# A change to a kernel

A Trainium2 kernel in Tile for eight cores. Each change is traced through the code before it is run; then its result is given, and at the end why.

## The inputs

From the reference program:

~~~python
kernel_name = 'mk_prb_d1_jaxref_r8_79b53e'
~~~

The reference program's inputs, by name, type and shape, before any split over the cores:

~~~text
L0_attn_x: bfloat16 [8, 256, 128]
L0_attn_norm_g: bfloat16 [128]
L0_attn_norm_b: bfloat16 [128]
L0_attn_Wq: bfloat16 [128, 1024]
L0_attn_Wkv: bfloat16 [128, 2048]
L0_attn_q_scale: bfloat16 [64]
L0_attn_k_scale: bfloat16 [64]
L0_attn_null_kv: bfloat16 [16, 4, 64]
L0_attn_Wout: bfloat16 [1024, 128]
L0_ffn_sg_w: bfloat16 [256, 128]
L0_ffn_su_w: bfloat16 [256, 128]
L0_ffn_sd_w: bfloat16 [128, 256]
L0_ffn_router_w: bfloat16 [8, 128]
L0_ffn_routing_bias: bfloat16 [8]
L0_ffn_wg: bfloat16 [8, 256, 128]
L0_ffn_wu: bfloat16 [8, 256, 128]
L0_ffn_wd: bfloat16 [8, 128, 256]
~~~

## The kernel

This version passes the check below.

~~~python
import math
import concourse.tile as tile
from concourse import bass, mybir
from concourse.kernels.custom_comms.mesh import tile_mesh_allgather_device
F32 = mybir.dt.float32
BF16 = mybir.dt.bfloat16
U16 = mybir.dt.uint16
ALU = mybir.AluOpType
ACT = mybir.ActivationFunctionType
AX = mybir.AxisListType
H, DH = 16, 64
EPS = 1e-5
def input_shard_spec():
    return {"L0_attn_x": (("core_a", "core_b", "hbm"), None, None)}
def _slopes():
    start = 2.0 ** (-(2.0 ** (-(math.log2(H) - 3))))
    return [start * start**i for i in range(H)]
ET = mybir.EngineType
ORDERED = {ET.PE, ET.Activation, ET.DVE, ET.Pool, ET.SP}
CEN = (64.0, 165.0)
def kernel(tc, ins, outs):
    nc = tc.nc
    out = outs[0]
    x = ins["L0_attn_x"]
    sl = _slopes()
    dram_w = nc.dram_tensor("w_rows", [16, 128], BF16)
    with (
        tc.sbuf_pool(name="const", bufs=1) as cp,
        tc.sbuf_pool(name="work", bufs=1) as wp,
        tc.sbuf_pool(name="rot", bufs=3) as rp,
        tc.psum_pool(name="ps", bufs=8) as ps,
        nc.allow_low_precision("bf16 operands for the tensor engine"),
        tc.manual_schedule(engines=ORDERED),
    ):
        def P(shape=(128, 512), dt=F32):
            return ps.tile(list(shape), dt, name="p", tag="p")
        x_sb = wp.tile([128, 2, 128], BF16, name="x_sb")
        nc.sync.dma_start(out=x_sb[:], in_=x[0].rearrange("(t p) d -> p t d", p=128))
        nc.scalar.preload_act_table_set("natural_log_exp_and_others")
        rw = wp.tile([8, 128], BF16, name="rw")
        nc.scalar.dma_start(out=rw[:], in_=ins["L0_ffn_router_w"][:, :])
        gb = wp.tile([128, 2], BF16, name="gb")
        nc.scalar.dma_start(out=gb[:, 0:1], in_=ins["L0_attn_norm_g"][:].unsqueeze(1))
        nc.scalar.dma_start(out=gb[:, 1:2], in_=ins["L0_attn_norm_b"][:].unsqueeze(1))
        wq = wp.tile([128, 1024], BF16, name="wq")
        wk = wp.tile([128, 1024], BF16, name="wk")
        wv = wp.tile([128, 1024], BF16, name="wv")
        nc.sync.dma_start(out=wq[:], in_=ins["L0_attn_Wq"][:, :])
        nc.sync.dma_start(out=wk[:], in_=ins["L0_attn_Wkv"][:, 0:1024])
        nc.sync.dma_start(out=wv[:], in_=ins["L0_attn_Wkv"][:, 1024:2048])
        qks = wp.tile([64, 2], BF16, name="qks")
        wgT = wp.tile([128, 1, 2304], BF16, name="wgT")
        wuT = wp.tile([128, 1, 2304], BF16, name="wuT")
        wdT = wp.tile([128, 2, 1152], BF16, name="wdT")
        wo = wp.tile([128, 8, 128], BF16, name="wo")
        for dst, wname, sname in ((wgT, "L0_ffn_wg", "L0_ffn_sg_w"), (wuT, "L0_ffn_wu", "L0_ffn_su_w")):
            nc.sync.dma_start_transpose(dst[:, :, 0:256], ins[sname][:, :])
            nc.sync.dma_start_transpose(dst[:, :, 256:2304], ins[wname].rearrange("e i h -> (e i) h"))
        zz = cp.tile([128, 512], BF16, name="zz")
        nc.vector.memset(zz[:], 0.0)
        idb = cp.tile([128, 128], BF16, name="idb")
        nc.gpsimd.affine_select(
            out=idb[:], in_=zz[:, 0:128], compare_op=ALU.not_equal, fill=1.0, base=0,
            pattern=[[-1, 128]], channel_multiplier=1,
        )
        def warm(n):
            pz = P()
            for _ in range(n):
                nc.tensor.matmul(pz[:], zz[:, 0:128], zz[:], start=True, stop=True)
        warm(4)
        one = cp.tile([128, 128], BF16, name="one")
        nc.vector.memset(one[:], 1.0)
        ones = cp.tile([128, 4, 32], BF16, name="ones")
        nc.vector.memset(ones[:], 0.0)
        for jj in range(4):
            for a in range(2):
                nc.vector.memset(ones[a * 64 : (a + 1) * 64, jj, 2 * jj + a : 2 * jj + a + 1], 1.0)
        ind = cp.tile([128, 4, 8], BF16, name="ind")
        nc.gpsimd.affine_select(out=ind[:], in_=zz[:, 0:32].rearrange("p (b r) -> p b r", b=4),
                                compare_op=ALU.not_equal, fill=2.0**8, base=0,
                                pattern=[[-32, 4], [-1, 8]], channel_multiplier=1)
        sel = cp.tile([128, 4, 8, 64], BF16, name="sel")
        nc.vector.tensor_copy(sel[:], ind[:].unsqueeze(3).to_broadcast([128, 4, 8, 64]))
        slo = cp.tile([128, 16], F32, name="slo")
        hid = cp.tile([128, 16], F32, name="hid")
        nc.gpsimd.iota(hid[:], pattern=[[1, 16]], base=1, channel_multiplier=0, allow_small_or_imprecise_dtypes=True)
        nc.scalar.activation(slo[:], hid[:], ACT.Exp, scale=math.log(sl[0]))
        pos = cp.tile([128, 4], F32, name="pos")
        for v, off in enumerate((-CEN[0], -CEN[1], 128.0 - CEN[1])):
            nc.gpsimd.iota(pos[:, v : v + 1], pattern=[[0, 1]], base=int(off), channel_multiplier=1,
                           allow_small_or_imprecise_dtypes=True)
        nc.vector.memset(pos[:, 3:4], CEN[0] - CEN[1])
        io = cp.tile([128, 8], F32, name="io")
        nc.gpsimd.iota(io[:], pattern=[[1, 8]], base=0, channel_multiplier=0, allow_small_or_imprecise_dtypes=True)
        pi = wp.tile([128, 2, 4], F32, name="pi")
        for g in range(4):
            nc.gpsimd.iota(pi[32 * g : 32 * (g + 1)], pattern=[[4 * int(CEN[0] - CEN[1]), 2], [-8, 4]],
                           base=-8 - 4 * int(CEN[0]), channel_multiplier=1, allow_small_or_imprecise_dtypes=True)
        rb = wp.tile([128, 8], BF16, name="rb")
        nc.gpsimd.dma_start(out=rb[:], in_=ins["L0_ffn_routing_bias"][:].partition_broadcast(128))
        nul = wp.tile([128, 128], BF16, name="nul")
        nc.gpsimd.memset(nul[:], 0.0)
        nc.gpsimd.dma_start(
            out=nul[0:128:4, :], in_=ins["L0_attn_null_kv"][:, :, :].rearrange("h (n c) d -> (h n) (c d)", n=2)
        )
        for n, nm in enumerate(("L0_attn_q_scale", "L0_attn_k_scale")):
            nc.gpsimd.dma_start(out=qks[:, n : n + 1], in_=ins[nm][:].unsqueeze(1))
        ns = wp.tile([128, 64], F32, name="ns")
        nn = wp.tile([128, 2], F32, name="nn")
        nk = wp.tile([128, 2, 64], BF16, name="nk")
        nkm = cp.tile([128, 2, 32], BF16, name="nkm")
        nkb = wp.tile([128, 4, 2, 32], BF16, name="nkb")
        pm = wp.tile([128, 2, 4], F32, name="pm")
        pq = wp.tile([128, 4], F32, name="pq")
        nva = wp.tile([128, 2, 4, 65], BF16, name="nva")
        pn = wp.tile([128, 256], BF16, name="pn")
        def null_masks_a():
            nc.gpsimd.memset(nkm[:], 1.0)
            for a in range(2):
                q = nkm[a * 64 : (a + 1) * 64]
                for base, s0 in ((-8 * a, 1), (8 * a + 7, -1)):
                    nc.gpsimd.affine_select(out=q, in_=q, compare_op=ALU.is_ge, fill=0.0, base=base,
                                            pattern=[[-16 * s0, 2], [s0, 32]], channel_multiplier=0)
        def null_masks_b():
            for g in range(4):
                b = slice(32 * g, 32 * (g + 1))
                nc.vector.tensor_tensor(pm[b], pi[b],
                                        slo[b, 4 * g : 4 * g + 4].unsqueeze(1).to_broadcast([32, 2, 4]), op=ALU.mult)
            nc.vector.tensor_scalar(pq[:], pi[:, 0, :], -8.0 - 4.0 * CEN[0], None, op0=ALU.is_equal)
            nc.vector.scalar_tensor_tensor(out=pq[:], in0=pi[:, 0, :], scalar=-4.0 - 4.0 * CEN[0], in1=pq[:],
                                           op0=ALU.is_equal, op1=ALU.add)
            nc.scalar.activation(pm[:], pm[:], ACT.Exp, scale=0.25)
        def null_keys_a():
            nc.vector.reduce_sum(nn[:, 0:1], ns[:], axis=AX.X)
            nc.vector.tensor_scalar(nn[:, 0:1], nn[:, 0:1], 1e-24, 2.0**16, op0=ALU.max, op1=ALU.mult)
        def null_keys_b():
            for a in range(2):
                nc.vector.tensor_scalar(nk[:, a, :], nul[:, 0:64], nn[:, 1:2], 2.0**8, op0=ALU.mult, op1=ALU.mult)
            pnk = P((128, 4, 32), BF16)
            nc.tensor.transpose(pnk[:].rearrange("p g c -> p (g c)"), nk[:].rearrange("p a d -> p (a d)"), idb[:])
            nc.vector.tensor_tensor(nkb[:], nkm[:].unsqueeze(1).to_broadcast([128, 4, 2, 32]),
                                    pnk[:].unsqueeze(2).to_broadcast([128, 4, 2, 32]), op=ALU.mult)
        def null_values():
            nc.gpsimd.tensor_tensor(pm[:], pm[:], pq[:].unsqueeze(1).to_broadcast([128, 2, 4]), op=ALU.mult)
            nc.gpsimd.tensor_copy(nva[:, :, :, 64:65], pm[:].unsqueeze(3))
            nc.gpsimd.tensor_tensor(nva[:, :, :, 0:64],
                                    nul[:, 64:128].unsqueeze(1).unsqueeze(1).to_broadcast([128, 2, 4, 64]),
                                    pm[:].unsqueeze(3).to_broadcast([128, 2, 4, 64]), op=ALU.mult)
        pxr = P((128, 2, 256), BF16)
        nc.tensor.transpose(pxr[:, 1, 0:8], rw[:], idb[0:8, 0:8])
        for t in range(2):
            nc.tensor.transpose(pxr[:, 0, t * 128 : (t + 1) * 128], x_sb[:, t, :], idb[:])
        xr = wp.tile([128, 2, 256], BF16, name="xr")
        nc.scalar.copy(xr[:, 0, :], pxr[:, 0, :])
        nc.scalar.copy(xr[:, 1, 0:8], pxr[:, 1, 0:8])
        pl = P((128, 3, 8))
        nc.tensor.matmul(pl[:, 2, :], one[:], xr[:, 1, 0:8], start=True, stop=True)
        for t in range(2):
            nc.tensor.matmul(pl[:, t, :], xr[:, 0, t * 128 : (t + 1) * 128], xr[:, 1, 0:8], start=False, stop=True,
                             skip_group_check=True)
        st = wp.tile([128, 2, 6], F32, name="st")
        mv = wp.tile([128, 2, 2], F32, name="mv")
        for t in range(2):
            nc.vector.bn_stats(st[:, t, :], x_sb[:, t, :])
        for t in range(2):
            nc.vector.bn_aggr(mv[:, t, :], st[:, t, :])
        vv = wp.tile([128, 2, 2], F32, name="vv")
        nc.vector.tensor_scalar(vv[:, 0, :], mv[:, :, 1], 1.0 + EPS, EPS * EPS, op0=ALU.mult, op1=ALU.add)
        nc.vector.tensor_scalar(vv[:, 1, :], mv[:, :, 1], EPS, None, op0=ALU.add)
        nc.scalar.activation(vv[:], vv[:], ACT.Ln)
        arg = cp.tile([128, 4, 16], F32, name="arg")
        nc.vector.tensor_tensor(arg[:], pos[:].unsqueeze(2).to_broadcast([128, 4, 16]),
                                slo[:].unsqueeze(1).to_broadcast([128, 4, 16]), op=ALU.mult)
        av = cp.tile([128, 4, 16], BF16, name="av")
        nc.scalar.activation(av[:], arg[:], ACT.Exp)
        null_masks_b()
        nc.gpsimd.tensor_tensor(ns[:], nul[:, 0:64], nul[:, 0:64], op=ALU.mult)
        null_values()
        qk8 = cp.tile([128, 1], F32, name="qk8")
        for a in range(2):
            nc.gpsimd.tensor_tensor(qk8[64 * a : 64 * a + 64], qks[:, 0:1], qks[:, 1:2], op=ALU.mult)
        nc.gpsimd.tensor_scalar(qk8[:], qk8[:], 8.0, None, op0=ALU.mult)
        null_masks_a()
        rs = wp.tile([128, 2, 2], F32, name="rs")
        nc.scalar.activation(rs[:], vv[:], ACT.Exp, scale=-0.5)
        gbf = wp.tile([128, 2], F32, name="gbf")
        nc.scalar.copy(gbf[:], gb[:])
        xqn = wp.tile([128, 2, 2, 128], BF16, name="xqn")
        xqT = wp.tile([128, 256], BF16, name="xqT")
        xnT = wp.tile([128, 256], BF16, name="xnT")
        pt = [P((128, 256), BF16) for _ in range(2)]
        for c in range(2):
            for t in range(2):
                nc.vector.tensor_scalar(xqn[:, c, t, :], x_sb[:, t, :], mv[:, t, 0:1], rs[:, c, t : t + 1],
                                        op0=ALU.subtract, op1=ALU.mult)
        for c in range(2):
            for t in range(2):
                nc.tensor.transpose(pt[c][:, t * 128 : (t + 1) * 128], xqn[:, c, t, :], idb[:])
        nc.scalar.copy(xnT[:], pt[1][:])
        nc.vector.tensor_scalar(xqT[:], pt[0][:], gbf[:, 0:1], gbf[:, 1:2], op0=ALU.mult, op1=ALU.add)
        rsum = wp.tile([128, 8], F32, name="rsum")
        nl = wp.tile([128, 2, 8], F32, name="nl")
        nc.vector.tensor_copy(rsum[:], pl[:, 2, :])
        for t in range(2):
            nc.vector.scalar_tensor_tensor(out=nl[:, t, :], in0=rsum[:], scalar=mv[:, t, 0:1], in1=pl[:, t, :],
                                           op0=ALU.mult, op1=ALU.subtract)
        for t in range(2):
            nc.vector.scalar_tensor_tensor(out=nl[:, t, :], in0=nl[:, t, :], scalar=rs[:, 1, t : t + 1], in1=rb[:],
                                           op0=ALU.mult, op1=ALU.subtract)
        prob = wp.tile([128, 2, 8], F32, name="prob")
        mx = wp.tile([128, 2, 8], F32, name="mx")
        mi = wp.tile([128, 2, 8], U16, name="mi")
        mf = wp.tile([128, 2, 2], F32, name="mf")
        sm = wp.tile([128, 2], F32, name="sm")
        tp = wp.tile([128, 2, 2], F32, name="tp")
        wr = wp.tile([128, 2, 2, 8], F32, name="wr")
        wt = wp.tile([128, 2, 8], BF16, name="wt")
        wrow = wp.tile([16, 128], BF16, name="wrow")
        wb = wp.tile([128, 2, 8, 128], BF16, name="wb")
        def router_a():
            nc.scalar.activation(nl[:], nl[:], ACT.Exp)
        def router_b():
            nc.vector.tensor_scalar(nl[:], nl[:], 1.0, None, op0=ALU.add)
            nc.vector.reciprocal(prob[:], nl[:])
        def router_b2():
            for t in range(2):
                nc.vector.max(mx[:, t, :], prob[:, t, :])
            for t in range(2):
                nc.vector.max_index(mi[:, t, :], mx[:, t, :], prob[:, t, :])
        def router_c():
            nc.gpsimd.tensor_tensor(sm[:], mx[:, :, 0], mx[:, :, 1], op=ALU.add)
            nc.gpsimd.tensor_copy(mf[:], mi[:, :, 0:2])
            nc.vector.reciprocal(sm[:], sm[:])
        def router_d():
            nc.gpsimd.tensor_tensor(tp[:], mx[:, :, 0:2], sm[:].unsqueeze(2).to_broadcast([128, 2, 2]), op=ALU.mult)
            for t in range(2):
                for k in range(2):
                    nc.gpsimd.tensor_scalar(wr[:, t, k, :], io[:], mf[:, t, k : k + 1], tp[:, t, k : k + 1],
                                            op0=ALU.is_equal, op1=ALU.mult)
            nc.gpsimd.tensor_tensor(wt[:], wr[:, :, 0, :], wr[:, :, 1, :], op=ALU.add)
        def router_e():
            pw = P((16, 128), BF16)
            nc.tensor.transpose(pw[:], wt[:].rearrange("p t e -> p (t e)"), idb[:])
            return pw
        def router_f(pw):
            nc.scalar.copy(wrow[:], pw[:])
            nc.sync.dma_start(out=dram_w[:, :], in_=wrow[:])
            nc.sync.dma_start(out=wb[:].rearrange("p t e n -> p (t e n)"),
                              in_=dram_w[:, :].rearrange("a b -> (a b)").partition_broadcast(128))
            nc.sync.dma_start_transpose(wdT[:, :, 0:128], ins["L0_ffn_sd_w"][:, :])
            nc.sync.dma_start_transpose(wdT[:, :, 128:1152], ins["L0_ffn_wd"].rearrange("e h i -> (e h) i"))
            nc.sync.dma_start(out=wo[:], in_=ins["L0_attn_Wout"].rearrange("(j p) d -> p j d", p=128))
        xw = wp.tile([128, 8, 256], BF16, name="xw")
        def weigh(e0, e1, eng):
            eng.tensor_tensor(
                xw[:, e0:e1, :].rearrange("p e (t n) -> p e t n", t=2),
                wb[:, :, e0:e1, :].rearrange("p t e n -> p e t n"),
                xnT[:].rearrange("p (t n) -> p t n", t=2).unsqueeze(1).to_broadcast([128, e1 - e0, 2, 128]),
                op=ALU.mult,
            )
        raw = {n: wp.tile([128, 8, 256], BF16, name=n + "raw") for n in "qk"}
        hat = {n: wp.tile([128, 8, 256], BF16, name=n + "hat") for n in "qk"}
        sqs = {n: wp.tile([128, 8, 256], BF16, name=n + "sq") for n in "qk"}
        qh, kh = hat["q"], hat["k"]
        def project(g):
            out_p = []
            for w, src in ((wq, xqT), (wk, xnT)):
                p = P((128, 2, 256))
                for j in (2 * g, 2 * g + 1):
                    nc.tensor.matmul(p[:, j % 2, :], w[:, j * 128 : (j + 1) * 128], src[:], start=True, stop=True)
                out_p.append(p)
            return out_p
        def evac(g, n, p):
            nc.scalar.copy(raw[n][:, 2 * g : 2 * g + 2, :], p[:])
        def square(g, n, eng):
            s = slice(2 * g, 2 * g + 2)
            if eng is nc.scalar:
                eng.activation(sqs[n][:, s, :], raw[n][:, s, :], ACT.Square)
                return
            eng.tensor_tensor(sqs[n][:, s, :], raw[n][:, s, :], raw[n][:, s, :], op=ALU.mult)
        rr = {}
        BATCH = ((0, 1), (2, 3), (4, 5, 6, 7))
        def norms(k):
            n2 = P((128, 128))
            pairs = BATCH[k]
            for j in pairs:
                for n in range(2):
                    for th in range(2):
                        b = 32 * (2 * n + th)
                        nc.tensor.matmul(n2[b : b + 32, :], ones[:, j - pairs[0], :],
                                         sqs["qk"[n]][:, j, th * 128 : (th + 1) * 128],
                                         start=(j == pairs[0]), stop=(j == pairs[-1]), skip_group_check=True,
                                         tile_position=(0, b))
            return n2
        def norm_clamp(k, n2):
            c = wp.tile([128, 128], F32, name=f"n2_{k}")
            nc.vector.tensor_scalar(c[:], n2[:], 1e-24, 2.0**16, op0=ALU.max, op1=ALU.mult)
            return c
        def norm_root(k, c):
            nc.scalar.activation(c[:], c[:], ACT.Ln)
            r = wp.tile([128, 128], BF16, name=f"r_{k}")
            nc.scalar.activation(r[:], c[:], ACT.Exp, scale=-0.5)
            rr[k] = r
        def spread(g, n):
            k = min(g, 2)
            p = P((128, 2, 256))
            for j in (2 * g, 2 * g + 1):
                jj = j - BATCH[k][0]
                for th in range(2):
                    nc.tensor.matmul(p[:, j % 2, th * 128 : (th + 1) * 128],
                                     sel[:, 2 * n + th, 2 * jj : 2 * jj + 2, :].rearrange("p a d -> p (a d)"),
                                     rr[k][:], start=True, stop=True)
            return p
        def scale(g, n, p):
            s = slice(2 * g, 2 * g + 2)
            if n == 0:
                nc.vector.scalar_tensor_tensor(out=qh[:, s, :], in0=raw["q"][:, s, :], scalar=qk8[:], in1=p[:],
                                               op0=ALU.mult, op1=ALU.mult)
            else:
                nc.vector.tensor_tensor(kh[:, s, :], raw["k"][:, s, :], p[:], op=ALU.mult)
        pr = wp.tile([128, 16, 384], BF16, name="pr")
        def scores(j):
            pp = [P(), P()]
            for c, k0, q0 in ((0, 0, 0), (256, 128, 128)):
                for a in range(2):
                    r = slice(a * 64, (a + 1) * 64)
                    nc.tensor.matmul(pp[a][:, c : c + 256 - q0], kh[r, j, k0 : k0 + 128], qh[r, j, q0:256],
                                     start=True, stop=True)
            return pp
        def numer(j, pp):
            for a in range(2):
                nc.scalar.activation(pr[:, 2 * j + a, :], pp[a][:, 0:384], ACT.Exp)
            s = slice(2 * j, 2 * j + 2)
            for c in (0, 256):
                nc.gpsimd.affine_select(out=pr[:, s, c : c + 128], in_=pr[:, s, c : c + 128],
                                        compare_op=ALU.is_ge, fill=0.0, base=0, pattern=[[0, 2], [1, 128]],
                                        channel_multiplier=-1)
        va = wp.tile([128, 3, 16, 65], BF16, name="va")
        def value_mm(kt, c):
            p = P((128, 8, 64))
            nc.tensor.matmul(p[:], xnT[:, kt * 128 : (kt + 1) * 128], wv[:, c * 512 : (c + 1) * 512],
                             start=True, stop=True)
            return p
        def value_ev(kt, c, p):
            s = slice(c * 8, (c + 1) * 8)
            nc.vector.tensor_tensor(va[:, 2 * kt, s, 0:64], p[:],
                                    av[:, 2 * kt, s].unsqueeze(2).to_broadcast([128, 8, 64]), op=ALU.mult)
        def nulls(half):
            p = P((128, 256))
            for jj in range(2):
                for g in (2 * half, 2 * half + 1):
                    nc.tensor.matmul(p[32 * g : 32 * (g + 1), :], nkb[:, g, jj, :], qh[:, 2 * g + jj, :],
                                     start=(jj == 0), stop=(jj == 1), skip_group_check=True,
                                     tile_position=(0, 32 * g))
            r = slice(64 * half, 64 * half + 64)
            nc.scalar.activation(pn[r], p[r], ACT.Exp)
        ob = wp.tile([128, 2, 16, 64], BF16, name="ob")
        def attend(g):
            h0, n = 4 * g, 4
            res = [P((128, n, 65)), P((128, n, 65))]
            for qt in range(2):
                nc.tensor.matmul(res[qt][:], pn[32 * g : 32 * g + 32, qt * 128 : (qt + 1) * 128],
                                 nva[32 * g : 32 * g + 32, qt], start=True, stop=False, skip_group_check=True,
                                 tile_position=(32 * g, 0))
            for qt in range(2):
                po = res[qt]
                blocks = [(0, 0)] if qt == 0 else [(1, 128), (2, 256)]
                for h in range(h0, h0 + n):
                    for v, c in blocks:
                        nc.tensor.matmul(po[:, h - h0, :], pr[:, h, c : c + 128], va[:, v, h, :], start=False,
                                         stop=(v, c) == blocks[-1], skip_group_check=True)
            return res
        def normalise(g, res):
            h0, n = 4 * g, 4
            rl = rp.tile([128, 2, 4], F32, name="rl")
            for qt in range(2):
                nc.vector.reciprocal(rl[:, qt, :], res[qt][:, :, 64])
            for qt in range(2):
                nc.vector.tensor_tensor(ob[:, qt, h0 : h0 + n, :], res[qt][:, :, 0:64],
                                        rl[:, qt, :].unsqueeze(2).to_broadcast([128, n, 64]), op=ALU.mult)
        hh = wp.tile([128, 9, 2, 256], BF16, name="hh")
        pf = {}
        def up(e):
            pg = P((128, 2, 256))
            pu = P((128, 2, 256))
            for i in range(2):
                c = slice(e * 256 + i * 128, e * 256 + (i + 1) * 128)
                nc.tensor.matmul(pg[:, i, :], wgT[:, 0, c], xnT[:], start=True, stop=True)
            for i in range(2):
                c = slice(e * 256 + i * 128, e * 256 + (i + 1) * 128)
                nc.tensor.matmul(pu[:, i, :], wuT[:, 0, c], xnT[:] if e == 0 else xw[:, e - 1, :],
                                 start=True, stop=True)
            return pg, pu
        def gate(e, p):
            sg = rp.tile([128, 2, 256], BF16, name="sg")
            nc.scalar.activation(sg[:], p[0][:], ACT.Silu)
            nc.vector.tensor_tensor(hh[:, e], p[1][:], sg[:], op=ALU.mult)
        def down(e):
            if e == 0:
                pf[0] = P((128, 2, 128))
            for t in range(2):
                for i in range(2):
                    nc.tensor.matmul(pf[0][:, t, :], hh[:, e, i, t * 128 : (t + 1) * 128],
                                     wdT[:, i, e * 128 : (e + 1) * 128], start=(e == 0 and t == 0 and i == 0),
                                     stop=(e == 8 and i == 1), skip_group_check=True)
        xa = wp.tile([128, 2, 128], F32, name="xa")
        def attn_tr(qt):
            pt = P((128, 8, 128), BF16)
            for j in range(8):
                nc.tensor.transpose(pt[:, j, :], ob[:, qt, 2 * j : 2 * j + 2, :].rearrange("p h d -> p (h d)"), idb[:])
            ot = rp.tile([128, 8, 128], BF16, name="ot")
            nc.scalar.copy(ot[:], pt[:])
            return ot
        def attn_mm(qt, ot):
            pa = P((128, 128))
            for j in range(8):
                nc.tensor.matmul(pa[:], ot[:, j, :], wo[:, j, :], start=(j == 0), stop=(j == 7))
            nc.vector.tensor_tensor(xa[:, qt, :], pa[:], x_sb[:, qt, :], op=ALU.add)
        for v in (0, 2):
            nc.gpsimd.tensor_copy(va[:, v, :, 64:65], av[:, v, :].unsqueeze(2))
        p0 = project(0)
        p1 = project(1)
        p2 = project(2)
        evac(0, "q", p0[0])
        evac(0, "k", p0[1])
        router_a()
        null_keys_a()
        evac(1, "q", p1[0])
        evac(1, "k", p1[1])
        square(0, "q", nc.vector)
        square(0, "k", nc.vector)
        n20 = norms(0)
        router_b()
        square(1, "q", nc.vector)
        c0 = norm_clamp(0, n20)
        nc.scalar.activation(nn[:, 0:1], nn[:, 0:1], ACT.Ln)
        evac(2, "q", p2[0])
        norm_root(0, c0)
        square(1, "k", nc.vector)
        router_b2()
        router_c()
        n21 = norms(1)
        c1 = norm_clamp(1, n21)
        nc.scalar.activation(nn[:, 1:2], nn[:, 0:1], ACT.Exp, scale=-0.5)
        evac(2, "k", p2[1])
        s0q = spread(0, 0)
        s0k = spread(0, 1)
        p3 = project(3)
        scale(0, 0, s0q)
        router_d()
        scale(0, 1, s0k)
        norm_root(1, c1)
        s1q = spread(1, 0)
        s1k = spread(1, 1)
        evac(3, "k", p3[1])
        evac(3, "q", p3[0])
        square(2, "k", nc.gpsimd)
        square(2, "q", nc.scalar)
        square(3, "q", nc.scalar)
        sc0 = scores(0)
        sc1 = scores(1)
        numer(0, sc0)
        scale(1, 0, s1q)
        square(3, "k", nc.vector)
        scale(1, 1, s1k)
        pw = router_e()
        router_f(pw)
        numer(1, sc1)
        v00 = value_mm(0, 0)
        value_ev(0, 0, v00)
        n22 = norms(2)
        c2 = norm_clamp(2, n22)
        norm_root(2, c2)
        sc2 = scores(2)
        null_keys_b()
        numer(2, sc2)
        v01 = value_mm(0, 1)
        value_ev(0, 1, v01)
        sc3 = scores(3)
        numer(3, sc3)
        s2q = spread(2, 0)
        s2k = spread(2, 1)
        scale(2, 0, s2q)
        scale(2, 1, s2k)
        nulls(0)
        s3q = spread(3, 0)
        s3k = spread(3, 1)
        sc4 = scores(4)
        weigh(0, 1, nc.gpsimd)
        numer(4, sc4)
        nc.vector.tensor_tensor(va[:, 1], va[:, 0], av[:, 3, :].unsqueeze(2).to_broadcast([128, 16, 65]),
                                op=ALU.mult)
        sc5 = scores(5)
        scale(3, 0, s3q)
        scale(3, 1, s3k)
        numer(5, sc5)
        v10 = value_mm(1, 0)
        value_ev(1, 0, v10)
        sc6 = scores(6)
        sc7 = scores(7)
        numer(6, sc6)
        v11 = value_mm(1, 1)
        value_ev(1, 1, v11)
        nulls(1)
        numer(7, sc7)
        weigh(1, 2, nc.gpsimd)
        weigh(2, 4, nc.gpsimd)
        at0 = attend(0)
        normalise(0, at0)
        at1 = attend(1)
        normalise(1, at1)
        weigh(4, 6, nc.gpsimd)
        weigh(6, 8, nc.gpsimd)
        u0 = up(0)
        at2 = attend(2)
        normalise(2, at2)
        gate(0, u0)
        at3 = attend(3)
        normalise(3, at3)
        u1 = up(1)
        gate(1, u1)
        u2 = up(2)
        gate(2, u2)
        t0 = attn_tr(0)
        u3 = up(3)
        down(0)
        t1 = attn_tr(1)
        gate(3, u3)
        down(1)
        u4 = up(4)
        attn_mm(0, t0)
        gate(4, u4)
        down(2)
        u5 = up(5)
        attn_mm(1, t1)
        gate(5, u5)
        down(3)
        for e in range(6, 9):
            u = up(e)
            gate(e, u)
            down(e - 2)
        down(7)
        down(8)
        mine = wp.tile([128, 2, 128], BF16, name="mine")
        nc.vector.tensor_tensor(mine[:], pf[0][:], xa[:], op=ALU.add)
        every = wp.tile([128, 8, 256], BF16, name="every")
        tile_mesh_allgather_device(tc, every[:], mine[:].rearrange("p t d -> p (t d)"), "R p f -> S p R f",
                                   replica_groups=[list(range(8))])
        for r in range(8):
            eng = nc.sync if r % 2 == 0 else nc.scalar
            eng.dma_start(out=out[r].rearrange("(t p) d -> p t d", p=128),
                          in_=every[:, r, :].rearrange("p (t d) -> p t d", t=2))
~~~

## The check

Each version is built for the chip and then run in the instruction-level simulator with its race detector on. The run must end, and the outputs must be finite and agree with the reference within bounds. A version can fail by a data race, a semaphore race, a deadlock, NaN or inf, wrong values, a read of memory that it has not written, or a refusal by the build. The simulator fills memory that was never written with NaN and refuses most reads of bytes that still belong to an earlier tile. Tile gives a tile its slot at its first write; tiles of one tag take their slots in the order in which the code first writes them, while other ready work may be reordered; a deadlock over slots is found when the kernel is built. The race detector takes semaphore waits and drains, with what follows from them, as order. Queue order serves between TensorE's matmuls and transposes, except in the row-tile case below; on another engine it does not order a compute instruction's write after an earlier compute instruction's read, whatever the distance. It also counts as data races, when nothing orders them, two engines on one PSUM bank and 32-partition quadrant, reads included; two matmuls from different row tiles of one tiling mode into one bank and quadrant; and two Pool instructions in which different Q7 cores both read or both write the same 16 partitions, the cores being counted from each operand's start partition. A wait on an engine's compute instruction covers its earlier compute instructions. Most reads of SBUF or PSUM bytes last written under another tensor's name are refused, padding included.

## Change 1, to the kernel above

~~~diff
--- before.py
+++ after.py
@@ -5,6 +5,7 @@
 F32 = mybir.dt.float32
 BF16 = mybir.dt.bfloat16
 U16 = mybir.dt.uint16
+I32 = mybir.dt.int32
 ALU = mybir.AluOpType
 ACT = mybir.ActivationFunctionType
 AX = mybir.AxisListType
@@ -112,7 +113,8 @@
         nkb = wp.tile([128, 4, 2, 32], BF16, name="nkb")
         pm = wp.tile([128, 2, 4], F32, name="pm")
         pq = wp.tile([128, 4], F32, name="pq")
-        nva = wp.tile([128, 2, 4, 65], BF16, name="nva")
+        nvx = wp.tile([128, 2, 262], BF16, name="nvx")
+        nva = nvx[:, :, 0:260].rearrange("p q (h d) -> p q h d", d=65)
         pn = wp.tile([128, 256], BF16, name="pn")
         def null_masks_a():
             nc.gpsimd.memset(nkm[:], 1.0)
@@ -143,6 +145,7 @@
         def null_values():
             nc.gpsimd.tensor_tensor(pm[:], pm[:], pq[:].unsqueeze(1).to_broadcast([128, 2, 4]), op=ALU.mult)
             nc.gpsimd.tensor_copy(nva[:, :, :, 64:65], pm[:].unsqueeze(3))
+            nc.gpsimd.tensor_copy(nvx[:, 1, 260:262], pq[:, 0:2])
             nc.gpsimd.tensor_tensor(nva[:, :, :, 0:64],
                                     nul[:, 64:128].unsqueeze(1).unsqueeze(1).to_broadcast([128, 2, 4, 64]),
                                     pm[:].unsqueeze(3).to_broadcast([128, 2, 4, 64]), op=ALU.mult)
@@ -249,7 +252,10 @@
                               in_=dram_w[:, :].rearrange("a b -> (a b)").partition_broadcast(128))
             nc.sync.dma_start_transpose(wdT[:, :, 0:128], ins["L0_ffn_sd_w"][:, :])
             nc.sync.dma_start_transpose(wdT[:, :, 128:1152], ins["L0_ffn_wd"].rearrange("e h i -> (e h) i"))
+            nc.sync.dma_start(out=nv0[:].rearrange("n (h d) -> n h d", d=64),
+                              in_=ins["L0_attn_null_kv"].rearrange("h (n c) d -> n c h d", n=2)[:, 1])
             nc.sync.dma_start(out=wo[:], in_=ins["L0_attn_Wout"].rearrange("(j p) d -> p j d", p=128))
+        nv0 = wp.tile([2, 1024], BF16, name="nv0")
         xw = wp.tile([128, 8, 256], BF16, name="xw")
         def weigh(e0, e1, eng):
             eng.tensor_tensor(
@@ -355,29 +361,38 @@
             r = slice(64 * half, 64 * half + 64)
             nc.scalar.activation(pn[r], p[r], ACT.Exp)
         ob = wp.tile([128, 2, 16, 64], BF16, name="ob")
+        rl = wp.tile([128, 2, 16], F32, name="rl")
+        ez = wp.tile([128, 2], F32, name="ez")
         def attend(g):
             h0, n = 4 * g, 4
-            res = [P((128, n, 65)), P((128, n, 65))]
+            res = [P((128, 264)), P((128, 264))]
+            view = [t[:, 0:260].rearrange("p (h d) -> p h d", d=65) for t in res]
             for qt in range(2):
-                nc.tensor.matmul(res[qt][:], pn[32 * g : 32 * g + 32, qt * 128 : (qt + 1) * 128],
-                                 nva[32 * g : 32 * g + 32, qt], start=True, stop=False, skip_group_check=True,
+                c = 262 if g == 0 and qt == 1 else 260
+                nc.tensor.matmul(res[qt][:, 0:c], pn[32 * g : 32 * g + 32, qt * 128 : (qt + 1) * 128],
+                                 nvx[32 * g : 32 * g + 32, qt, 0:c], start=True, stop=False, skip_group_check=True,
                                  tile_position=(32 * g, 0))
             for qt in range(2):
-                po = res[qt]
                 blocks = [(0, 0)] if qt == 0 else [(1, 128), (2, 256)]
                 for h in range(h0, h0 + n):
                     for v, c in blocks:
-                        nc.tensor.matmul(po[:, h - h0, :], pr[:, h, c : c + 128], va[:, v, h, :], start=False,
+                        nc.tensor.matmul(view[qt][:, h - h0, :], pr[:, h, c : c + 128], va[:, v, h, :], start=False,
                                          stop=(v, c) == blocks[-1], skip_group_check=True)
-            return res
-        def normalise(g, res):
+            if g == 0:
+                for h in range(2):
+                    nc.tensor.matmul(res[1][:, 260 + h : 261 + h], pr[:, h, 128:256], one[:, 0:1], start=False,
+                                     stop=True, skip_group_check=True)
+            return view, res[1]
+        def normalise(g, at):
+            res, last = at
             h0, n = 4 * g, 4
-            rl = rp.tile([128, 2, 4], F32, name="rl")
             for qt in range(2):
-                nc.vector.reciprocal(rl[:, qt, :], res[qt][:, :, 64])
+                nc.vector.reciprocal(rl[:, qt, h0 : h0 + 4], res[qt][:, :, 64])
+            if g == 0:
+                nc.vector.tensor_tensor(ez[:], last[:, 260:262], rl[:, 1, 0:2], op=ALU.mult)
             for qt in range(2):
                 nc.vector.tensor_tensor(ob[:, qt, h0 : h0 + n, :], res[qt][:, :, 0:64],
-                                        rl[:, qt, :].unsqueeze(2).to_broadcast([128, n, 64]), op=ALU.mult)
+                                        rl[:, qt, h0 : h0 + 4].unsqueeze(2).to_broadcast([128, n, 64]), op=ALU.mult)
         hh = wp.tile([128, 9, 2, 256], BF16, name="hh")
         pf = {}
         def up(e):
@@ -404,6 +419,7 @@
                                      wdT[:, i, e * 128 : (e + 1) * 128], start=(e == 0 and t == 0 and i == 0),
                                      stop=(e == 8 and i == 1), skip_group_check=True)
         xa = wp.tile([128, 2, 128], F32, name="xa")
+        xs = wp.tile([128, 2], F32, name="xs")
         def attn_tr(qt):
             pt = P((128, 8, 128), BF16)
             for j in range(8):
@@ -415,7 +431,81 @@
             pa = P((128, 128))
             for j in range(8):
                 nc.tensor.matmul(pa[:], ot[:, j, :], wo[:, j, :], start=(j == 0), stop=(j == 7))
-            nc.vector.tensor_tensor(xa[:, qt, :], pa[:], x_sb[:, qt, :], op=ALU.add)
+            nc.vector.scalar_tensor_tensor(out=xa[:, qt, :], in0=pa[:], scalar=1.0, in1=x_sb[:, qt, :],
+                                           op0=ALU.mult, op1=ALU.add, accum_out=xs[:, qt : qt + 1])
+        flags = wp.tile([128, 68], BF16, name="flags")
+        zr = wp.tile([128, 2, 16], F32, name="zr")
+        cnt = wp.tile([1, 1], I32, name="cnt")
+        def check_rows():
+            nc.gpsimd.tensor_tensor(zr[:], rl[:], av[:, 0:3:2, :], op=ALU.mult)
+            nc.gpsimd.tensor_scalar(flags[:, 0:32], zr[:].rearrange("p t h -> p (t h)"), math.exp(72.0), None,
+                                    op0=ALU.is_le)
+            nc.gpsimd.tensor_scalar(flags[:, 32:64], rl[:].rearrange("p t h -> p (t h)"), 2e-38, None, op0=ALU.is_ge)
+            nc.gpsimd.tensor_scalar(flags[:, 64:66], ez[:], math.exp(60.0), None, op0=ALU.is_le)
+        def check_out():
+            nc.gpsimd.tensor_scalar(flags[:, 66:68], xs[:], 0.0, 0.0, op0=ALU.mult, op1=ALU.is_equal)
+        def check_sum():
+            pc = P((1, 68))
+            nc.tensor.matmul(pc[:], one[:, 0:1], flags[:], start=True, stop=True)
+            return pc
+        def check_count(pc):
+            nc.vector.reduce_sum(cnt[:], pc[:], axis=AX.X)
+        def exact_attention():
+            kx = wp.tile([128, 8, 258], BF16, name="kx")
+            xe = wp.tile([128, 258], BF16, name="xe")
+            vx = wp.tile([128, 3, 1024], BF16, name="vx")
+            dist = wp.tile([128, 2, 258], F32, name="dist")
+            nc.vector.tensor_copy(kx[:, :, 2:258], kh[:])
+            for a in range(2):
+                for jj in range(2):
+                    c0 = 8 * (2 * jj + a)
+                    nc.vector.tensor_copy(
+                        kx[64 * a : 64 * a + 64].rearrange("p (g j) c -> p g j c", j=2)[:, :, jj, 0:2],
+                        nkb[64 * a : 64 * a + 64, :, jj, c0 : c0 + 8 : 4])
+            nc.vector.memset(xe[:, 0:2], 0.0)
+            nc.vector.tensor_copy(xe[:, 2:258], xnT[:])
+            for c, m in ((0, 128), (1, 128), (2, 2)):
+                for b in range(2):
+                    p = P()
+                    nc.tensor.matmul(p[0:m, :], xe[:, 128 * c : 128 * c + m], wv[:, 512 * b : 512 * b + 512],
+                                     start=True, stop=True)
+                    nc.scalar.copy(vx[0:m, c, 512 * b : 512 * b + 512], p[0:m, :])
+            nc.scalar.copy(vx[0:2, 0, :], nv0[:])
+            for qt in range(2):
+                nc.gpsimd.iota(dist[:, qt, :], pattern=[[1, 258]], base=-2 - 128 * qt, channel_multiplier=-1,
+                               allow_small_or_imprecise_dtypes=True)
+                nc.gpsimd.affine_select(out=dist[:, qt, :], in_=dist[:, qt, :], compare_op=ALU.is_ge, fill=-1e30,
+                                        base=2 + 128 * qt, pattern=[[-1, 258]], channel_multiplier=1)
+            for h in range(H):
+                j, r = h // 2, slice(64 * (h % 2), 64 * (h % 2) + 64)
+                for qt in range(2):
+                    n = 130 + 128 * qt
+                    p = P((128, 258))
+                    nc.tensor.matmul(p[:, 0:n], qh[r, j, 128 * qt : 128 * qt + 128], kx[r, j, 0:n], start=True,
+                                     stop=True)
+                    sb = rp.tile([128, 258], F32, name="fs")
+                    nc.vector.scalar_tensor_tensor(out=sb[:, 0:n], in0=dist[:, qt, 0:n], scalar=sl[h], in1=p[:, 0:n],
+                                                   op0=ALU.mult, op1=ALU.add)
+                    fm = rp.tile([128, 2], F32, name="fm")
+                    nc.vector.reduce_max(fm[:, 0:1], sb[:, 0:n], axis=AX.X)
+                    nc.vector.tensor_scalar(fm[:, 0:1], fm[:, 0:1], -1.0, None, op0=ALU.mult)
+                    fp = rp.tile([128, 258], BF16, name="fp")
+                    nc.scalar.activation(fp[:, 0:n], sb[:, 0:n], ACT.Exp, bias=fm[:, 0:1], accum_out=fm[:, 1:2])
+                    ptr = P((128, 3, 128), BF16)
+                    fT = rp.tile([128, 3, 128], BF16, name="fT")
+                    chunks = [(c, 128) for c in range(1 + qt)] + [(1 + qt, 2)]
+                    for c, m in chunks:
+                        nc.tensor.transpose(ptr[0:m, c, :], fp[:, 128 * c : 128 * c + m], idb[:])
+                    nc.scalar.copy(fT[:, 0 : 1 + qt, :], ptr[:, 0 : 1 + qt, :])
+                    nc.scalar.copy(fT[0:2, 1 + qt, :], ptr[0:2, 1 + qt, :])
+                    po = P((128, 64))
+                    for c, m in chunks:
+                        nc.tensor.matmul(po[:], fT[0:m, c, :], vx[0:m, c, 64 * h : 64 * h + 64], start=(c == 0),
+                                         stop=(m == 2))
+                    nc.vector.reciprocal(fm[:, 1:2], fm[:, 1:2])
+                    nc.vector.tensor_scalar(ob[:, qt, h, :], po[:], fm[:, 1:2], None, op0=ALU.mult)
+            for qt in range(2):
+                attn_mm(qt, attn_tr(qt))
         for v in (0, 2):
             nc.gpsimd.tensor_copy(va[:, v, :, 64:65], av[:, v, :].unsqueeze(2))
         p0 = project(0)
@@ -517,6 +607,7 @@
         gate(0, u0)
         at3 = attend(3)
         normalise(3, at3)
+        check_rows()
         u1 = up(1)
         gate(1, u1)
         u2 = up(2)
@@ -534,13 +625,20 @@
         u5 = up(5)
         attn_mm(1, t1)
         gate(5, u5)
+        check_out()
         down(3)
         for e in range(6, 9):
             u = up(e)
             gate(e, u)
             down(e - 2)
+            if e == 6:
+                pc = check_sum()
+                check_count(pc)
         down(7)
         down(8)
+        good = nc.values_load(cnt[:], min_val=0, max_val=68 * 128)
+        with tc.If(good != 68 * 128, preferred_fallthrough_block=False):
+            exact_attention()
         mine = wp.tile([128, 2, 128], BF16, name="mine")
         nc.vector.tensor_tensor(mine[:], pf[0][:], xa[:], op=ALU.add)
         every = wp.tile([128, 8, 256], BF16, name="every")
~~~

### Trace

1. The hunks in order.
 - `I32` is added.
 - `nva` becomes a view of columns 0:260 of the new tile `nvx` [128,2,262].
 - `null_values` gains a Pool copy into `nvx[:, 1, 260:262]`.
 - `router_f` gains an SP DMA into `nv0` [2,1024].
 - `rl` moves from `rp` to `wp` as [128,2,16], and `ez` is new.
 - `attend` allocates [128,264] PSUM tiles, widens one null matmul to 262 columns and adds two one-column matmuls.
 - `normalise` also writes `ez`.
 - `attn_mm` uses `scalar_tensor_tensor` with `accum_out` into `xs`.
 - `flags`, `zr`, `cnt`, the `check_*` helpers and `exact_attention` are new.
 - The main sequence gains the checks, `values_load` and `tc.If`.

2. Is any column of `nvx` read before it is written? Columns 0:260 are covered by the two writes through `nva` (64:65 and 0:64 of each head). Columns 260:262 are written only for index 1. The read is `nvx[32 * g : 32 * g + 32, qt, 0:c]` with c = 262 only for `g == 0 and qt == 1`. For g=0, qt=0 and for g=1, g=2 and g=3 it is 260. The unwritten pair `nvx[:, 0, 260:262]` is never named by a read. The source `pq` comes from DVE in `null_masks_b()`, called before `null_values()`.

3. PSUM in `attend(0)`. The tile is 264·4 = 1056 bytes, inside one 2 KiB bank. The null matmul with `start=True` clears the bank's bits and sets them for columns 0..261. The head matmuls with `start=False` add into `view[qt]`, columns 65·h..65·h+64, ending at 259. The extra matmuls add into columns 260 and 261, whose bits were set in the same bank, with `pr[:, h, 128:256]` as [128,128] and `one[:, 0:1]` as [128,1]. Is that block of `pr` written? `numer(0)` fills 0:384 for heads 0 and 1, long before. For g=1..3, columns 260:263 are neither written nor read.

4. Can the null matmul at row tile (32g,0) collide with the full-height ones in its bank? One uses K=32 and the others K=128, so they are not two row tiles of one mode, and queue order holds between TensorE instructions. The DVE read `last[:, 260:262]` touches the same tile after these writes, so Tile gives it a wait on TensorE.

5. `normalise`: `rl[:, qt, h0 : h0 + 4]` is written for h0 = 0, 4, 8 and 12, so all 32 columns are full after `normalise(3, at3)`. `ez` multiplies one PSUM operand by an SBUF one, within the limit of one PSUM tensor input that the Trainium skill states under PSUM engine access.

6. `check_rows` runs on Pool with SBUF operands only. `av[:, 0:3:2, :]` is [128,2,16], matching `rl` and `zr`. `flags` is filled at 0:32, 32:64, 64:66 and, in `check_out`, 66:68: all 68 columns. Every operand starts at partition 0, so each Q7 core keeps its own 16 partitions throughout.

7. Would the flags hold for ordinary data? The steepest slope is 0.707, and the largest exponent in `av` is about 0.707·90 = 64. With scores of a few units the denominator stays below about e^75, and 1/2e-38 is about e^87. `zr` is at most about e^(−self score), below e^72. For `ez` at query 128 the own key contributes about e^(−26), so the quotient is around e^47 at worst, below e^60. A flag that failed would only select the other branch.

8. `accum_out=xs[:, qt : qt + 1]`: both columns are written, by `attn_mm(0, t0)` and `attn_mm(1, t1)`, before `check_out()` in code order. The value serves only as a finiteness test through `xs * 0 == 0`. The main output remains `pa*1.0 + x_sb`, the old sum.

9. `check_sum`: `one[:, 0:1]` against `flags` gives [1,68], each entry at most 128, total 8704. That is exact in fp32, so `cnt` as int32 holds it. Is the integer reduction refused for low precision? `nc.allow_low_precision` encloses the code. `max_val=68 * 128` admits the full count.

10. Ordered queues and slots: could `pc` block? At e=6 it comes after `up(6)` and `down(4)`. Live are `pf[0]`, the pair of `up(6)` and `pc`: four of eight. Its input needs Pool's `check_out`, which needs the DVE sum from `attn_mm(1)`; both precede it in code. DVE frees `pc` in `check_count` after `gate(6)`. No cycle forms.

11. `nv0`: `router_f` is called after the tile line, so the closure resolves. Source `"h (n c) d -> n c h d"` at c=1 is [2,16,64], matching the destination. It is a plain SP DMA between transposes, and a transpose next to ordinary DMAs needs no serialising.

12. The branch body must build even if not taken. `kx` null columns: destination [64,4,2], source `nkb[..., jj, c0 : c0 + 8 : 4]` also [64,4,2]; for a=1, jj=1, c0=24 gives columns 24 and 28, inside 32.
 - qt=0 has n=130 and chunks (0,128),(1,2); qt=1 has n=258 and (0,128),(1,128),(2,2). Every `fT` and `vx` row read is written, `vx[0:2, 2]` included.
 - `dist` is key minus query with −2 and −1 for the nulls, as in `pi`.
 - PSUM tiles are at most one bank (`P()` is 2048 bytes); p, `ptr` and `po` plus `pf[0]` fit in eight slots.
 - Matmul operands share partitions 64·(h%2). Pool touches only `dist` in SBUF.
 - The added tiles come to about 22 KiB on roughly 120 KiB, far from 208.

13. Does anything after the branch race with it? `mine` reads `xa`, written on either path, and Tile schedules an `If` as one unit and gives the read of `xa` its wait. How `values_load` and `tc.If` lower under `manual_schedule` is not printed; no printed line conflicts with them. `exact_attention` calls `Exp` after `Silu`; the needed table load is put in by the compiler's pass, as the Trainium skill states for activations.

14. Weighing: no printed line leaves a read unwritten, an access unordered or a slot cycle. The riskiest new access is the pair of PSUM columns 260:262, closed by `c = 262 if g == 0 and qt == 1 else 260` together with the Pool copy into `nvx[:, 1, 260:262]`. The remaining doubt is in building the conditional region. The forecast is a pass.

Verdict before the run: it passes the check (chance of passing: 75 in 100).

### Result

The version deadlocked.

~~~text
concourse.bass_interp.DeadlockException: Deadlock detected!
Tile p_854 (needed by I-842, BassTileConditionalBlock from kernel.py::640) is waiting for a slot of tag 'p' (without tag= or offset=, a tile's tag is its name) of pool 'ps' (bufs=8); only 1 of that tag's slots is held (by p_708), but this control-flow block can't start until as many are free as its body uses.
If the tiles on a line above must be live at the same time, raise bufs= for their tag or give some of them another tag.
Core 0, ins I-1596, InstTensorTensor from kernel.py::643 deadlocked waiting for instruction I-1594, InstTensorScalarPtr from kernel.py::434 to complete in instruction I-1596
Core 0, ins I-1596, InstTensorTensor from kernel.py::643 deadlocked waiting for instruction I-1573, InstTensorScalarPtr from kernel.py::434 to complete in instruction I-1596
Core 0, ins I-1596, InstTensorTensor from kernel.py::643 deadlocked waiting for instruction I-842, BassTileConditionalBlock from kernel.py::640 to start in instruction I-1596
Core 0, ins I-1600, InstRemoteDMABroadcastHostgenTriggerAnt from custom_comms/mesh.py::135 deadlocked waiting for instruction I-842, BassTileConditionalBlock from kernel.py::640 to start in instruction I-1600
Core 0, ins I-1601, InstRegisterAlu from custom_comms/mesh.py::135 deadlocked waiting for instruction I-1600, InstRemoteDMABroadcastHostgenTriggerAnt from custom_comms/mesh.py::135 to start in instruction I-1601
Core 0, ins I-1603, InstRemoteDMABroadcastHostgenTriggerAnt from custom_comms/mesh.py::144 deadlocked waiting for instruction I-1600, InstRemoteDMABroadcastHostgenTriggerAnt from custom_comms/mesh.py::135 to complete in instruction I-1603
Core 0, ins I-1603, InstRemoteDMABroadcastHostgenTriggerAnt from custom_comms/mesh.py::144 deadlocked waiting for instruction I-1596, InstTensorTensor from kernel.py::643 to complete in instruction I-1603
[cut]
~~~

## Trying a fix

The message's block is I-842, the `tc.If` at line 640. It waits for slots of tag `p` while p_708 holds one of eight. Seven are free, so the body must use all eight: `exact_attention()` calls `P` 106 times (6 for `vx`, 32·3 in the head loop, 4 in `attn_tr` and `attn_mm`). The held tile is most likely `pf[0]`, the only PSUM tile still read after the branch, by `mine` at line 643 (I-1596). That read waits for the block to start, and the block waits for the slot. The new `tc.If` before `mine` sets this off. The other printed lines follow from it; the rest is cut. A repair can end the use of `pf[0]` before the branch. Copying it to SBUF does so; adding `xa` there would not, since the arm rewrites `xa`.

~~~diff
--- before.py
+++ after.py
@@ -637,9 +637,11 @@
         down(7)
         down(8)
+        ffn = wp.tile([128, 2, 128], F32, name="ffn")
+        nc.vector.tensor_copy(ffn[:], pf[0][:])
         good = nc.values_load(cnt[:], min_val=0, max_val=68 * 128)
         with tc.If(good != 68 * 128, preferred_fallthrough_block=False):
             exact_attention()
         mine = wp.tile([128, 2, 128], BF16, name="mine")
-        nc.vector.tensor_tensor(mine[:], pf[0][:], xa[:], op=ALU.add)
+        nc.vector.tensor_tensor(mine[:], ffn[:], xa[:], op=ALU.add)
         every = wp.tile([128, 8, 256], BF16, name="every")
         tile_mesh_allgather_device(tc, every[:], mine[:].rearrange("p t d -> p (t d)"), "R p f -> S p R f",
~~~

After the copy no tile of tag `p` is used on both sides of the branch, so all eight slots come free before it. The shared tag `ot` has no tile in use there either. The fp32 copy keeps the sum unchanged, and 1 KiB per partition is small. The copy needs only `down(8)`, so no new cycle forms. What remains is what the build stop hid: the lowering of the conditional, the arm and the flags. A pass is likely. Chance of passing: 82 in 100.

The patched version passed the check.

The pass confirms that the kernel builds and gives correct values once `pf[0]` is copied out before the branch. It does not show that the arm was taken, and the patched version was not run on a chip. The patch cures the fault and keeps the whole change, for one more DVE copy. The cause says "adding `xa` there would not": that would also end the use of `pf[0]`, but would leave a stale sum when the arm rewrites `xa`.

## Why change 1 failed

The deciding rule is in the message: a control-flow block "can't start until as many are free as its body uses". The body asks for its slots before it starts, even though tiles could rotate through them inside; its demand is likely capped at the tag's `bufs`. Before the change no block stood between `down(8)` and the add into `mine`, so holding `pf[0]` until that add was harmless.

On a chip. The build stops while the instructions are being ordered, so no program exists and nothing reaches a chip.

The trace in hindsight. Step 12 went wrong: "p, `ptr` and `po` plus `pf[0]` fit in eight slots". It counted tiles live at one moment in the body and took that as the number of slots the block needs free to start. It never counted what the body asks for in total, nor asked whether a tile held at the start could be freed without the block.

The printed code showed the two halves: `P` is called anew in each of 32 trips on a tag with `bufs=8`, and `pf[0]` is written before `with tc.If(...)` and read after it. A block scheduled as one unit cannot wait midway for a reader that comes after it.

Step 10 examined slots only for `pc`. Step 11 misplaces the `nv0` DMA: in `router_f` it stands after both `wdT` transposes, the last DMA transposes in the code, not between transposes; this did not affect the result. Step 13 took "schedules an `If` as one unit" as reassurance, although that property is what makes the slots a condition for starting. Step 14's claim of no slot cycle falls with them.

To carry over. When a change puts a body that makes tiles of a rotating tag inside a control-flow block such as `tc.If`, compare the slots the whole body asks for (likely up to `bufs`) with those left by tiles written before the block and still used after it. Peak liveness inside the body is not enough.
